# A change to a kernel

A Trainium2 kernel in raw Bass. Each change is traced through the code before it is run; then its result is given, and at the end why.

## The inputs

From the reference program:

~~~python
kernel_name = 'mk_perceiver_d2_seqx_r4_f1c90a'
~~~

The reference program's inputs, by name, type and shape:

~~~text
x: float32 [8, 64, 512]
ctx_1024: float32 [8, 1601, 256]
mask_BxS2_bf1: bool [8, 1601]
L0_xattn_Wq: float32 [512, 512]
L0_xattn_bq: float32 [512]
L0_xattn_Wk: float32 [256, 512]
L0_xattn_bk: float32 [512]
L0_xattn_Wv: float32 [256, 512]
L0_xattn_bv: float32 [512]
L0_xattn_Wkv_dca: float32 [256, 1024]
L0_xattn_bkv_dca: float32 [1024]
L0_xattn_qn_w: float32 [32]
L0_xattn_qn_b: float32 [32]
L0_xattn_kn_w: float32 [32]
L0_xattn_kn_b: float32 [32]
L0_xattn_kn_dca_w: float32 [32]
L0_xattn_kn_dca_b: float32 [32]
L0_xattn_Wo: float32 [512, 512]
L0_xattn_bo: float32 [512]
L0_attn_W_Q: float32 [16, 128, 512]
L0_attn_W_K: float32 [16, 128, 512]
L0_attn_W_V: float32 [16, 128, 512]
L0_attn_W_O: float32 [16, 512, 128]
L0_ffn_gate_w: float32 [8, 512]
L0_ffn_w_up: float32 [1408, 512]
L0_ffn_w_gate: float32 [1408, 512]
L0_ffn_w_down: float32 [512, 1408]
L0_ffn_up_A: float32 [8, 16, 512]
L0_ffn_up_B: float32 [8, 1408, 16]
L0_ffn_gate_A: float32 [8, 16, 512]
L0_ffn_gate_B: float32 [8, 1408, 16]
L0_ffn_down_A: float32 [8, 16, 1408]
L0_ffn_down_B: float32 [8, 512, 16]
L1_xattn_Wq: float32 [512, 2048]
L1_xattn_Wk: float32 [256, 1024]
L1_xattn_Wv: float32 [256, 1024]
L1_xattn_Wo: float32 [2048, 512]
L1_attn_w_qkv: float32 [2560, 512]
L1_attn_w_o: float32 [512, 2048]
L1_ffn_w_up: float32 [1024, 512]
L1_ffn_w_down: float32 [512, 1024]
~~~

## The kernel

This version passes the check below. Parts that the changes do not touch are left out, as marked.

~~~python
from contextlib import ExitStack
import numpy as np
import concourse.bass as bass
import concourse.mybir as mybir
F32 = mybir.dt.float32
F32R = mybir.dt.float32r
BF16 = mybir.dt.bfloat16
U8 = mybir.dt.uint8
U32 = mybir.dt.uint32
ALU = mybir.AluOpType
ACT = mybir.ActivationFunctionType
AX = mybir.AxisListType
P = 128
B, S, D = 8, 64, 512
# ... lines 15 to 182 left out
        R = self.probs[par]
# ... lines 184 to 522 left out
def x0_main_attention(nc, c, d, ps, qT, wkv, bk, kn, ctxT, y, load_context, y_loaded, load_output):
    with Stage(nc, "x0b") as st:
# ... lines 525 to 607 left out
        with nc.Block() as block:
# ... lines 609 to 615 left out
            def _(pe):
                def make(seq, e):
# ... lines 618 to 639 left out
                    if kind == "W":
# ... lines 641 to 657 left out
                    if kind == "V":
# ... lines 659 to 915 left out
            def _(act):
                def take(seq, e):
# ... lines 918 to 935 left out
                    if e[0] == "W":
# ... lines 937 to 944 left out
                    if e[0] == "V":
# ... lines 946 to 1016 left out
def self_attention_0(nc, c, d):
    with Stage(nc, "a0") as st:
# ... lines 1019 to 1045 left out
        def window(h, text):
            return [(h + {"W": 1, "N": -1, "F": -1, "V": -1, "O": -2}.get(w[0], 0), w[0], int(w[1:] or 0))
                    for w in text.split()]
        FULL_WINDOW = "W0 P0 N W1 P1 O W2 P2 G F S V"
        STEPS = HA // 2 - 2
        def plan(part):
            if part == "prologue":
                return ([(0, "W", k) for k in range(3)] + window(0, "W0 P0 W1 P1 W2 P2 G S")
                        + window(1, "W0 P0 N W1 P1 W2 P2 G F S V"))
            if part == "body":
                return window(0, FULL_WINDOW) + window(1, FULL_WINDOW)
            return window(0, FULL_WINDOW) + window(1, "P0 N P1 O P2 G F S V") + window(2, "N O F V") + window(3, "O")
# ... lines 1058 to 1081 left out
        with nc.Block() as block:
# ... lines 1083 to 1105 left out
            def _(pe):
# ... lines 1107 to 1115 left out
                def body(part, i, first):
                    for off, op, k in plan(part):
# ... lines 1118 to 1121 left out
                        if op == "W" and k == 0:
                            pe.wait_ge(wn_loaded[u], 48 * nth + 48)
                        if op == "G":
                            pe.wait_ge(won_loaded[u], 16 * nth + 16)
                        if op in "WG":
                            for j in range(DC):
                                src = wn[u][k][:, j * P:(j + 1) * P] if op == "W" else won[u][:, j, :]
# ... lines 1129 to 1156 left out
                        if op == "V":
# ... lines 1158 to 1163 left out
                        if op == "O":
# ... lines 1165 to 1174 left out
            def _(act):
# ... lines 1176 to 1180 left out
                def body(part, i, first):
                    for off, op, k in plan(part):
# ... lines 1183 to 1189 left out
                        if op == "W" and k == 2:
                            act.activation(wvT[u][:, :], src, ACT.Copy).then_inc(done, 1)
                        elif op == "W":
                            act.activation(wT[u][k][0][:, :], src, ACT.Copy).then_inc(wT_hi, 1)
                        if op == "G":
# ... lines 1195 to 1203 left out
                        if op == "V":
# ... lines 1205 to 1207 left out
            def _(v):
# ... lines 1209 to 1217 left out
                def body(part, i, first):
                    for off, op, k in plan(part):
                        u, h = off % 2, first + off
                        if op in "WGV":
                            if op == "W" and k == 2:
# ... lines 1223 to 1226 left out
                            hi_done, lo_done, n, (hi, lo) = {
                                "W": (wT_hi, wT_done, 2 * h + (k + 1), wT[u][k % 2]), "G": (wo_hi, wo_done, h + 1, woT[u]),
                                "V": (z_hi, z_done, h + 1, zT[u])}[op]
# ... lines 1230 to 1236 left out
                        if op == "N":
# ... lines 1238 to 1242 left out
E, R, HF = 8, 16, 1408
# ... lines 1244 to 1390 left out
def ffn_hidden(nc, c, d, ps, cb, mk, a0, ad, bdT):
    with Stage(nc, "fh") as st:
# ... lines 1393 to 1425 left out
        U, G, LOW = ps[:, 2, :], ps[:, 3, :], (ps[:, 4, :], ps[:, 5, :])
        def window(off, text):
            return [(off + {"W": 1, "w": 1, "L": 1, "l": 1, "A": -1}.get(w[0], 0), w[0], int(w[1:] or 0))
                    for w in text.split()]
        TILE = "U0 G0 W0 W1 w0 w1 U1 G1 A0 A1 L l D d"
        STEPS = (HT - 3) // 2
        assert HT == 2 * STEPS + 3
        def plan(part):
            if part == "prologue":
                return window(0, "W0 w0 W1 w1 L l") + window(1, "U0 G0 W0 W1 w0 w1 U1 G1 L l D d")
            if part == "body":
                return window(0, TILE) + window(1, TILE)
            return window(0, TILE) + window(1, "U0 G0 U1 G1 D d A0 A1") + window(2, "A0 A1")
# ... lines 1439 to 1464 left out
        with nc.Block() as block:
# ... lines 1466 to 1493 left out
            def _(pe):
# ... lines 1495 to 1498 left out
                def body(part, i, first):
                    for off, op, k in plan(part):
                        u, h = (off + 1) % 2, first + off
                        nth = nth_of_parity(part, i, off)
                        if op in "WLD":
                            out, done = wait_free(pe, part, i, (off, op, k))
                            if op == "W" and k == 0:
# ... lines 1506 to 1509 left out
                            srcs = {"W": [wn[u][k][:, j * P:(j + 1) * P] for j in range(DC)],
# ... lines 1511 to 1515 left out
                        if op in "UG":
                            m = "UG".index(op)
                            bank, ready, read = ((U, u_ready, silu_done), (G, g_ready, prod_done))[m]
# ... lines 1519 to 1573 left out
            def _(g_):
                def body(part, i, first):
                    for off, op, k in plan(part):
                        u, h = (off + 1) % 2, first + off
                        if op == "G" and k == 1:
# ... lines 1579 to 1587 left out
            def _(v):
# ... lines 1589 to 1597 left out
                def body(part, i, first):
                    for off, op, k in plan(part):
# ... lines 1600 to 1614 left out
                        if op == "G":
                            v.wait_ge(silu_done, 2 * h + k + 3)
                            v.wait_ge(g_ready, 2 * h + k + 1)
                            v.tensor_tensor(prod[k], silu[k], G, ALU.mult).then_inc(prod_done, 1)
# ... lines 1619 to 1744 left out
def x1_attention(nc, c, d, ps, qz, wkT, y, mask8, load_context, y_loaded, mask_loaded):
    with Stage(nc, "x1b") as st:
# ... lines 1747 to 1755 left out
        py = st.sb("py", [P, CC, COLS])
# ... lines 1757 to 1767 left out
        HERE = {1: ("Y", 2, 0), 3: ("Y", 2, 1), 5: ("Y", 3, 0), 6: ("Y", 3, 1), 7: ("Q", 1, 0), 8: ("Q", 1, 1)}
        AHEAD = {14: ("Q", 0, 0), 16: ("Q", 0, 1), 19: ("Y", 0, 0), 20: ("Y", 0, 1), 21: ("Y", 1, 0), 22: ("Y", 1, 1)}
# ... lines 1770 to 1777 left out
        def piece_parts(kind, i, ch):
            if kind == "Q":
# ... lines 1780 to 1782 left out
        def piece_width(kind, i):
            return COLS if kind == "Q" or QUADS1[i][1] > 1 else TAIL1
# ... lines 1785 to 2080 left out
def x1_output(nc, c, d, ps, zT):
    with Stage(nc, "x1c") as st:
        G = 2
        split_pair = lambda name, shape: [st.sb(f"{name}{i}", shape, F32R) for i in ("hi", "lo")]
        wo = [st.sb(f"wo{i}", [P, G, D]) for i in range(H1 // G)]
        w2 = [split_pair(f"w{u}", [P, G, D]) for u in range(2)]
        z2 = [split_pair(f"z{u}", [P, G, B * S]) for u in range(2)]
        loaded, projected = [st.sem(f"loaded{i}") for i in range(H1 // G)], st.sem("projected")
        w_hi, z_hi, w_done, z_done = st.sem("w_hi"), st.sem("z_hi"), st.sem("w_done"), st.sem("z_done")
        used = st.sem("used")
        with nc.Block() as block:
            @block.sync
            def _(sp):
                for i in range(H1 // G):
                    sp.dma_start(wo[i][:, :, :], d["L1_xattn_Wo"][i * G * P:(i + 1) * G * P, :]
                                 .rearrange("(h p) n -> p h n", p=P)).then_inc(loaded[i], 16)
            @block.tensor
            def _(pe):
                for i in range(H1 // G):
                    pe.wait_ge(w_done, i + 1)
                    pe.wait_ge(z_done, i + 1)
                    for t in range(T):
                        for j in range(G):
                            h = G * i + j
                            mm = matmul3(pe, ps[:, t, :], [a[:, j, t * P:(t + 1) * P] for a in z2[i % 2]],
                                         [a[:, j, :] for a in w2[i % 2]], start=(h == 0), stop=(h == H1 - 1))
                        if i == H1 // G - 1:
                            mm.then_inc(projected, 1)
                    if i < H1 // G - 1:
                        mm.then_inc(used, 1)
            @block.scalar
            def _(act):
                for i in range(H1 // G):
                    if i >= 2:
                        act.wait_ge(used, i - 1)
                    act.activation(z2[i % 2][0][:, :, :], zT[:, G * i:G * i + G, :], ACT.Copy).then_inc(z_hi, 1)
                    act.wait_ge(loaded[i], 16)
                    act.activation(w2[i % 2][0][:, :, :], wo[i][:, :, :], ACT.Copy).then_inc(w_hi, 1)
            @block.vector
            def _(v):
                for i in range(H1 // G):
                    v.wait_ge(z_hi, i + 1)
                    split(v, z2[i % 2][0][:, :, :], z2[i % 2][1][:, :, :], zT[:, G * i:G * i + G, :]).then_inc(z_done, 1)
                    v.wait_ge(w_hi, i + 1)
                    split(v, w2[i % 2][0][:, :, :], w2[i % 2][1][:, :, :], wo[i][:, :, :]).then_inc(w_done, 1)
                for t in range(T):
                    v.wait_ge(projected, t + 1)
                    v.tensor_tensor(c.X[:, t, :], c.X[:, t, :], ps[:, t, :], ALU.add)
HR, KVR, HDR = 32, 4, 64
PAIRSR = HR // KVR // 2
def self_attention_1(nc, c, d, load_after, gpsimd_after, scalar_after):
    with Stage(nc, "a1") as st:
        ps = st.psum()
        split_pair = lambda name, shape: [st.sb(f"{name}{i}", shape, F32R) for i in ("hi", "lo")]
        wn = [st.sb(f"wn{u}", [P, D]) for u in range(2)]
        won = [st.sb(f"won{u}", [P, DC, P]) for u in range(2)]
        wkvn = [st.sb(f"wkvn{k}", [HDR, D]) for k in range(2)]
        wT = [split_pair(f"wT{u}", [P, DC * P]) for u in range(2)]
        woT = [split_pair(f"woT{u}", [P, D]) for u in range(2)]
        wkT = split_pair("wkT", [P, DC, 2, HDR])
        wvT = st.sb("wvT", [P, DC, HDR])
        xT = split_pair("xT", [P, DC, B * S])
        zT = [split_pair(f"zT{u}", [P, B * S]) for u in range(2)]
        zeros = st.sb("zeros", [P, P], F32R)
        plain = [st.sb(f"plain{i}", [P, B * S]) for i in range(3)]
        straight = st.sb("straight", [P, B * S])
        crossed = st.sb("crossed", [P, B * S])
        cosine, sine = st.sb("cosine", [P, B * S]), st.sb("sine", [P, B * S])
        turn = st.sb("turn", [P, P])
        qT = [st.sb(f"qT{i}", [P, B * S]) for i in range(2)]
        kT = st.sb("kT", [P, B * S])
        vn = st.sb("vn", [P, T * HDR])
        pT = [st.sb(f"pT{u}", [P, T * P]) for u in range(2)]
        causal = st.sb("causal", [P, P])
        ln = NormTranspose(st, c, ps)
        sm = SmallSoftmax(st, HDR ** -0.5, causal[:, :].unsqueeze(1).broadcast_to([P, T, P]))
        wn_loaded = [st.sem(f"wn_loaded{u}") for u in range(2)]
        won_loaded = [st.sem(f"won_loaded{u}") for u in range(2)]
        kv_loaded, tables_loaded, zeroed = st.sem("kv_loaded"), st.sem("tables_loaded"), st.sem("zeroed")
        x_hi, x_done = st.sem("x_hi"), st.sem("x_done")
        wT_hi, wT_done = st.sem("wT_hi"), st.sem("wT_done")
        wo_hi, wo_done = st.sem("wo_hi"), st.sem("wo_done")
        kv_hi, kv_done = st.sem("kv_hi"), st.sem("kv_done")
        z_hi, z_done = st.sem("z_hi"), st.sem("z_done")
        v_done = st.sem("v_done")
        plain_done = st.sem("plain_done")
        straight_done = st.sem("straight_done")
        rotated = st.sem("rotated")
        apart = st.sem("apart")
        projected = st.sem("projected")
        full = [st.sem(f"full{i}") for i in range(4)]
        free = [st.sem(f"free{i}") for i in range(4)]
# ... lines 2173 to 2189 stand in the diff
        fills = lambda off, op, k: [] if op in "NO" else [(off, op, 0), (off, op, 1)] if op == "S" else [(off, op, k)]
        sched = Schedule(STEPS)
        for part in ("prologue", "body", "last"):
            sched.begin(part)
            fill = 0
            for entry in plan(part):
                for name in fills(*entry):
                    sched.add(name, fill % 4)
                    fill += 1
                if part == "body" and entry[1:] in (("B", 0), ("C", 0), ("A", 1)):
                    fill += 1
        def wait_free(pe, part, i, name):
            bank, n = sched.find(part, i, name)
            pe.wait_ge(free[bank], n + 1)
            return ps[:, bank, :], full[bank]
        def wait_full(eng, part, i, name):
            bank, n = sched.find(part, i, name)
            eng.wait_ge(full[bank], n + 1)
            return ps[:, bank, :], free[bank]
        def wait_copied(eng, part, i, name):
            bank, n = sched.find(part, i, name)
            eng.wait_ge(free[bank], n + 2)
        def head_no(part, i, off):
            return (i if part != "prologue" else -1) + (off + 2) // PAIRSR
        def rotation_no(part, i, off, k):
            return (1 + PAIRSR) * head_no(part, i, off) + (0 if k else 1 + (off + 2) % PAIRSR)
        def steps(eng, body):
            body("prologue", 0, -2)
            with eng.Fori(0, STEPS) as i:
                body("body", i, PAIRSR * i + 2)
            body("last", STEPS, PAIRS - 2)
        with nc.Block() as block:
            @block.sync
            def _(sp):
                w = d["L1_attn_w_qkv"]
                def load_query(u, m):
                    sp.dma_start(wn[u][:, :], w[bass.ds(m * P, P), :]).then_inc(wn_loaded[u], 16)
                def load_out(u, m):
                    sp.dma_start(won[u][:, :, :], d["L1_attn_w_o"][:, bass.ds(m * P, P)]
                                 .rearrange("(t p) n -> p t n", p=P)).then_inc(won_loaded[u], 16)
                def load_kv(g):
                    for k in range(2):
                        sp.dma_start(wkvn[k][:, :], w[bass.ds(g * HDR + (HR + KVR * k) * HDR, HDR), :]
                                     ).then_inc(kv_loaded, 16)
                def reload(u, m):
                    sp.wait_ge(wT_done, m - 1)
                    sp.sem_inc(apart, 1)
                    load_query(u, m)
                    sp.wait_ge(wo_done, m - 1)
                    sp.sem_inc(apart, 1)
                    load_out(u, m)
                load_kv(0)
                load_query(0, 0)
                for dst, src in ((turn, c.tables["turn"]), (cosine, c.tables["cosine"]), (sine, c.tables["sine"]),
                                 (causal, c.tables["causal"])):
                    sp.dma_start(dst[:, :], src).then_inc(tables_loaded, 16)
                load_query(1, 1)
                load_out(0, 0)
                load_out(1, 1)
                with sp.Fori(0, KVR - 1) as g:
                    sp.wait_ge(kv_done, 2 * g + 2)
                    sp.sem_inc(apart, 1)
                    load_kv(g + 1)
                    for j in range(PAIRSR):
                        reload(j % 2, PAIRSR * g + (j + 2))
                for j in range(2):
                    reload(j, PAIRS - 2 + j)
                load_after(sp)
            @block.gpsimd
            def _(g_):
                ln.gpsimd(g_)
                g_.wait_ge(tables_loaded, 64)
                def body(part, i, first):
                    for off, op, k in plan(part):
                        if op != "R":
                            continue
                        n = rotation_no(part, i, off, k)
                        src = plain[2 if k else off % 2]
                        g_.wait_ge(plain_done, n + 1)
                        g_.wait_ge(rotated, n + 1)
                        g_.sem_inc(apart, 1)
                        g_.tensor_tensor(straight[:, :], src[:, :], cosine[:, :], ALU.mult).then_inc(straight_done, 1)
# ... lines 2272 to 2274 left out
            def _(pe):
# ... lines 2276 to 2285 left out
                def body(part, i, first):
                    for off, op, k in plan(part):
# ... lines 2288 to 2292 left out
                        if op == "W":
# ... lines 2294 to 2298 left out
                        if op == "G":
# ... lines 2300 to 2323 left out
                        if op == "C":
# ... lines 2325 to 2351 left out
                        if op == "V":
# ... lines 2353 to 2362 left out
                        if op == "O":
# ... lines 2364 to 2373 left out
            def _(act):
# ... lines 2375 to 2379 left out
                def body(part, i, first):
                    for off, op, k in plan(part):
# ... lines 2382 to 2389 left out
                        if op == "W":
                            act.activation(wT[u][0][:, :], src, ACT.Copy).then_inc(wT_hi, 1)
                        if op == "G":
# ... lines 2393 to 2404 left out
                        if op == "C":
# ... lines 2406 to 2411 left out
                        if op == "V":
# ... lines 2413 to 2416 left out
            def _(v):
# ... lines 2418 to 2426 left out
                def body(part, i, first):
                    for off, op, k in plan(part):
                        u, m, g = off % 2, first + off, head_no(part, i, off)
                        if op in "WGV":
                            src, done = wait_full(v, part, i, (off, op, k))
                            hi_done, lo_done, (hi, lo) = {"W": (wT_hi, wT_done, wT[u]), "G": (wo_hi, wo_done, woT[u]),
                                                          "V": (z_hi, z_done, zT[u])}[op]
# ... lines 2434 to 2459 left out
                        if op == "N":
# ... lines 2461 to 2501 left out
def ternary_ffn(nc, c, d, wn, signed, wsum, loaded, signs_done, sums_done, low):
    with Stage(nc, "tf") as st:
# ... lines 2504 to 2527 left out
        W, Y = ps[:, 2:4, :], ps[:, 6:8, :]
# ... lines 2529 to 2533 left out
        with nc.Block() as block:
# ... lines 2535 to 2542 left out
            def _(pe):
# ... lines 2544 to 2554 left out
                def transform(n):
# ... lines 2556 to 2571 left out
                    for o in range(2 if down else 1):
                        for j in range(8 if down else 4):
# ... lines 2574 to 2577 left out
                            pe.matmul(W[:, bank, :], x2[0][:, j, :], rhs, start=(j == 0), stop=False)
                            mm = pe.matmul(W[:, bank, :], x2[1][:, j, :], rhs, start=False, stop=(j == (7 if down else 3)))
# ... lines 2580 to 2672 left out
            def _(v):
# ... lines 2674 to 2678 left out
                def transform(n):
# ... lines 2680 to 2689 left out
                    raw = both(W) if down else W[:, ups(n) % 2, :]
# ... lines 2691 to 2788 left out
~~~

## The check

Each version is built for the chip and then run in the instruction-level simulator with its race detector on. The run must end, and the outputs must be finite and agree with the reference within bounds. A version can fail by a data race, a semaphore race, a deadlock, NaN or inf, wrong values, a read of memory that it has not written, or a refusal by the build. The simulator fills memory that was never written with NaN and refuses most reads of bytes that still belong to an earlier tile.

## Change 1, to the kernel above

~~~diff
--- before.py
+++ after.py
@@ -2173,17 +2173,17 @@
         def window(off, text):
             return [(off + {"W": 1, "Q": 1, "A": 1, "N": -1, "F": -1, "V": -1, "O": -2}.get(w[0], 0), w[0], int(w[1:] or 0))
                     for w in text.split()]
-        HEAD = "N R1 R0 W O F0 F1 G S V C Q"
-        INNER = "N R0 W O F0 F1 G S V Q"
-        TAIL = "N R0 W A0 O F0 F1 G A1 S"
+        HEAD = "N W R1 R0 O F0 F1 G S Q V C"
+        INNER = "N W R0 O F0 F1 G S Q V"
+        TAIL = "N W R0 A0 O F0 F1 G A1 S"
         PAIRS = KVR * PAIRSR
         STEPS = KVR - 1
         def plan(part):
             if part == "prologue":
-                return (window(1, "A0 A1 W") + window(2, "B") + window(1, "Q") + window(2, "R1 R0 W G S C Q")
-                        + window(3, "N R0 W G F0 F1 S V Q"))
+                return (window(1, "A0 A1 W") + window(2, "B") + window(1, "Q") + window(2, "W R1 R0 G S C Q")
+                        + window(3, "N W R0 F0 F1 G S Q V"))
             if part == "body":
-                return (window(0, INNER) + window(1, TAIL) + window(2, "B") + window(1, "V Q") + window(2, HEAD)
+                return (window(0, INNER) + window(1, TAIL) + window(2, "B") + window(1, "Q V") + window(2, HEAD)
                         + window(3, INNER))
             return (window(0, INNER) + window(1, "N R0 O F0 F1 G S V") + window(2, "N O F0 F1 V")
                     + window(3, "O"))
~~~

### Trace

1. Hunk, line by line. HEAD, INNER and TAIL move W ahead of the R entries. HEAD and INNER put Q ahead of V, and HEAD moves C from before Q to after V. The prologue windows get the same moves, and window 3 also moves G behind F0 F1. The body's `window(1, "V Q")` becomes `"Q V"`. Touched: bank numbers from `fill % 4`, `full`/`free` counts, `wT`, `plain`, `vn`, `pT`, `zT`, `woT`, `wn`, `won`. No shape changes.

2. Fill counts. By `fills`, N and O make none, S makes two, and each other entry makes one. The new INNER and TAIL give 9 each, HEAD 11, B 1, and Q V 2. The body is 9+9+1+2+11+9 = 41, plus three skips = 44, as before. The skips stand at 16, 20 and 34, where they stood at 16, 20 and 33. Bank and count both come from `sched.find`, which every engine that uses the ring calls with the same names. Each part restarts with `fill = 0`, so every body trip has one layout. The inside of Schedule is left out.

3. Does a ring slot now wait on something later in the plan? HEAD: S at 29 and 30 (banks 1, 2), Q 31 (3), V 32 (0), C 33 (1). C now reuses the first S bank before the next N. In the old plan S lay at 17, 18, B at 19, and V at 21 (bank 1, that of S at 17). V is a vector entry (`if op in "WGV"`), and it preceded the next N there, so that S bank had to be free before N. Around TAIL, Q now takes 21 and V takes 22, the two S banks, while the old plan put V and Q on the same pair. The S release lines are omitted; nothing printed makes the second half differ.

4. Rotation counts. With `PAIRSR` 4, `rotation_no` gives 5·head for R1 and 5·head+1..4 for the R0s. Prologue: `plain_done` is made by B, Q(2), Q(3), Q(4), and rotations are R1, R0(2), R0(3), in that order. Body: R0(0), R0(1), R1, R0(2), R0(3); producers Q(1), B, Q(2), Q(3), Q(4). Each producer precedes its R, and relative orders are unchanged, so the GpSimd waits on `plain_done` and `rotated` keep their meaning.

5. Can Q, now earlier, overwrite `plain` under GpSimd? Q(h+1) writes the parity last read by R0(h-1). S(h-1), which uses that rotated query, and S(h) both precede Q(h+1) in every window, as does R0(h). GpSimd's wait for `rotated` serializes its own trips. PE reads come earlier on PE, and the Trainium skill's tensor-engine page states that matmuls complete in program order. The distance is still one window.

6. W earlier: W(h+1) writes `wT[(h+1)%2]`, last read by Q(h-1) at the end of window h-2. Its transposes come later on PE than that Q, and the copy needs the bank full; closed by the same PE order. W(h+1) and Q(h) use opposite parities.

7. Loads on the sync queue. `reload(u, m)` waits `wT_done >= m-1`, then `wo_done >= m-1`. For W(2) in prologue window 3: first `kv_done >= 2` (A0, A1 in window 1), then `wT_done >= 1` from W(0). For W(4) in the first TAIL: it stands behind `wo_done >= 2`, that is G(1), from prologue window 3. For W(15) in the last part: queued behind m = 14's `wo_done >= 13`, G(12), done in the last body trip. G(2)'s load needs `wo_done >= 1`, G(0). No wait points forward.

8. C against V on `vn`. HEAD is `S Q V C`: V is off 1, the old head's last pair, and C writes the new head. V's matmuls precede C's on PE, so a copy behind C's full comes after them. The next INNER has V at off 2, after C. Prologue: C in window 2, V in window 3. A1, the next writer of `wvT`, comes a trip later than C, in TAIL.

9. `pT`, `zT`, `woT`. F(h-1) and V(h-1) share window h, F first, and the next F follows V. O(h-2) still precedes G(h) and V(h-1). In prologue window 3, G(3) writes `woT[1]`, which has no reader before body; moving it behind F0 F1 meets nothing. In the last part, `Q(15)` closes window 0 and R0(15) opens window 1's work.

10. Weighing. No dependency is turned round, all compute engines walk one plan, and ring counts follow it. The riskiest access is C's write of `vn` on a reused S bank, closed by "S Q V C" together with `wait_free`. The remaining doubt is the omitted S and N release code, where a hang would arise. A pass is expected.

Verdict before the run: it passes the check (chance of passing: 87 in 100).

### Result

The version passed the check. It also gave the right result on a Trainium2 chip.

## Why change 1 passed

A near version failed with a data race:

~~~text
RaceCondition: Single-core race (core 0)
WRITE(a1_woT0hi) without proper synchronization with prior op READ(a1_woT0hi) which is PE instruction #10870, but this WRITE is only synchronized with PE instructions through #10857.
Prior Instruction I-23582 :  PE Matmult out=[dt.float32@a1_ps_set+3584:[[4096, 128], [1, 512]]] in=[dt.float32r@a1_woT0hi_set:[[512, 128], [1, 512]], dt.float32r@a1_zT0lo_set+384:[[512, 128], [1, 128]]] start_tensor_calc=False stop_tensor_calc=False tile_size=(128, 128) tile_position=(0, 0) 
[cut]
~~~

From that version to this one:

~~~diff
--- before.py
+++ after.py
@@ -2174,17 +2174,17 @@
             return [(off + {"W": 1, "Q": 1, "A": 1, "N": -1, "F": -1, "V": -1, "O": -2}.get(w[0], 0), w[0], int(w[1:] or 0))
                     for w in text.split()]
-        HEAD = "N W G R1 R0 O F0 F1 S V C Q"
-        INNER = "N W G R0 O F0 F1 S V Q"
-        TAIL = "N W G R0 A0 O F0 F1 A1 S"
+        HEAD = "N W R1 R0 O F0 F1 G S Q V C"
+        INNER = "N W R0 O F0 F1 G S Q V"
+        TAIL = "N W R0 A0 O F0 F1 G A1 S"
         PAIRS = KVR * PAIRSR
         STEPS = KVR - 1
         def plan(part):
             if part == "prologue":
-                return (window(1, "A0 A1 W") + window(2, "B") + window(1, "Q") + window(2, "W G R1 R0 S C Q")
-                        + window(3, "N W G R0 F0 F1 S V Q"))
+                return (window(1, "A0 A1 W") + window(2, "B") + window(1, "Q") + window(2, "W R1 R0 G S C Q")
+                        + window(3, "N W R0 F0 F1 G S Q V"))
             if part == "body":
-                return (window(0, INNER) + window(1, TAIL) + window(2, "B") + window(1, "V Q") + window(2, HEAD)
+                return (window(0, INNER) + window(1, TAIL) + window(2, "B") + window(1, "Q V") + window(2, HEAD)
                         + window(3, INNER))
-            return (window(0, INNER) + window(1, "N G R0 O F0 F1 S V") + window(2, "N O F0 F1 V")
+            return (window(0, INNER) + window(1, "N R0 O F0 F1 G S V") + window(2, "N O F0 F1 V")
                     + window(3, "O"))
         fills = lambda off, op, k: [] if op in "NO" else [(off, op, 0), (off, op, 1)] if op == "S" else [(off, op, k)]
~~~

In window h, G(h) refills `woT[h%2]`, which O(h-2) still reads, because the pair has two slots. The plan strings keep O before G: "O F0 F1 G" in HEAD and INNER, "A0 O F0 F1 G" in TAIL, and "O F0 F1 G S V" in the last part.

The G copies read a ring bank through `wait_full`, printed for the vector engine. G's transposes follow O's matmuls on the PE, and the tensor-engine page says matmuls complete in program order. A full G bank therefore also means that O(h-2) has finished reading. Change 1 preserves this order in every window that has both entries. Prologue window 3 has no O, so moving its G is harmless.

The near version put G directly after W (after N in the last part's window 1), ahead of O in every window that has both. G's bank could then fill before O(h-2) ran. Its message shows this: the write of `a1_woT0hi` is synchronized only through PE #10857, while matmul #10870 still reads `a1_woT0hi` with `a1_zT0lo`, the operands of O. The writer is cut from the message; it is likely the scalar copy for G that raises `wo_hi`. The rule comes from the code's order plus the page's PE completion order; the message confirms what its loss costs.

The trace in hindsight. The forecast was right. Step 9 decided it with "O(h-2) still precedes G(h)", but it did not spell out the slot reuse or the full-bank wait behind it, and step 10 named `vn` as riskiest instead.

False in step 9: "`Q(15)` closes window 0 and R0(15) opens window 1's work". With INNER ending "S Q V", V closes window 0, and N stands before R0 in window 1. Too broad in step 1: "The prologue windows get the same moves"; prologue window 2 keeps C before Q.

The counts in steps 2, 3, 4 and 7 recompute: 41 fills, 44 with skips, and the stated waits. Steps 3, 5, 6 and 8 rested on left-out release, query, copy and `vn` code. The result settles step 10's doubt about a hang, in the simulator and on the chip run.

To carry over. When reordering a software-pipelined plan, check for each double-buffered tile that the entry refilling a slot stays behind the entry two pairs back that reads it, when only PE order and the full-bank wait protect that slot.
